# A change to a kernel

A Trainium2 kernel in Tile for eight cores. Each change is traced through the code before it is run; then its result is given, and at the end why.

## The inputs

From the reference program:

~~~python
kernel_name = 'mk_recurrent_d1_jaxref_r8_b58ba0'
_drawn_inputs = setup_float32
def setup_float32(seed: int=0):
    np.random.seed(seed)
    _w = jnp.asarray
    def _L0_attn_setup():
        import jax, jax.numpy as jnp
        import numpy as np
        EMBED_DIM = 256
        NUM_HEADS = 32
        HEAD_DIM = EMBED_DIM // NUM_HEADS
        BATCH = 2
        SEQ_LEN = 256
        key = jax.random.key(0)
        ks = jax.random.split(key, 5)
        scale = 1.0 / np.sqrt(EMBED_DIM)
        x = jax.random.normal(ks[0], (BATCH, SEQ_LEN, EMBED_DIM), dtype=jnp.float32)
        Wq = jax.random.normal(ks[1], (EMBED_DIM, EMBED_DIM), dtype=jnp.float32) * scale
        Wk = jax.random.normal(ks[2], (EMBED_DIM, EMBED_DIM), dtype=jnp.float32) * scale
        Wv = jax.random.normal(ks[3], (EMBED_DIM, EMBED_DIM), dtype=jnp.float32) * scale
        Wo = jax.random.normal(ks[4], (EMBED_DIM, EMBED_DIM), dtype=jnp.float32) * scale
        return {'x': x, 'Wq': Wq, 'Wk': Wk, 'Wv': Wv, 'Wo': Wo}
    _L0_attn_in = _L0_attn_setup()
    def _L0_ffn_setup():
        import jax, jax.numpy as jnp
        import numpy as np
        N_GROUP = 8
        TOPK_GROUP = 3
        TOP_K = 6
        ROUTED_SCALE = 1.0
        key = jax.random.key(0)
        ks = jax.random.split(key, 8)
        B, S, H, I, E = (2, 256, 256, 128, 32)
        SI = 2 * I
        s = 0.02
        return {'hidden_states': jax.random.normal(ks[0], (B, S, H), jnp.float32), 'gate_weight': jax.random.normal(ks[1], (E, H), jnp.float32) * s, 'w1': jax.random.normal(ks[2], (E, I, H), jnp.float32) * s, 'w2': jax.random.normal(ks[3], (E, H, I), jnp.float32) * s, 'w3': jax.random.normal(ks[4], (E, I, H), jnp.float32) * s, 'sw1': jax.random.normal(ks[5], (SI, H), jnp.float32) * s, 'sw2': jax.random.normal(ks[6], (H, SI), jnp.float32) * s, 'sw3': jax.random.normal(ks[7], (SI, H), jnp.float32) * s}
    _L0_ffn_in = _L0_ffn_setup()
    _d = {'L0_attn_x': _L0_attn_in['x'], 'L0_attn_Wq': _L0_attn_in['Wq'], 'L0_attn_Wk': _L0_attn_in['Wk'], 'L0_attn_Wv': _L0_attn_in['Wv'], 'L0_attn_Wo': _L0_attn_in['Wo'], 'L0_ffn_gate_weight': _L0_ffn_in['gate_weight'], 'L0_ffn_w1': _L0_ffn_in['w1'], 'L0_ffn_w2': _L0_ffn_in['w2'], 'L0_ffn_w3': _L0_ffn_in['w3'], 'L0_ffn_sw1': _L0_ffn_in['sw1'], 'L0_ffn_sw2': _L0_ffn_in['sw2'], 'L0_ffn_sw3': _L0_ffn_in['sw3']}
    _x0 = _d['L0_attn_x']
    _d['L0_attn_x'] = jax.random.normal(jax.random.fold_in(jax.random.key(0), 1), (8, 512, 256), dtype=_x0.dtype)
    del _x0
    return _d
def setup_float32(seed=0):
    import zlib
    import numpy as np
    out = dict(_drawn_inputs(seed))
    spreads = {}
    factors = {'L0_attn_Wq': 7.196,
     'L0_attn_Wk': 7.267,
     'L0_attn_Wv': 7.167,
     'L0_attn_Wo': 7.189,
     'L0_ffn_gate_weight': 8.0,
     'L0_ffn_w1': 8.0,
     'L0_ffn_w2': 8.0,
     'L0_ffn_w3': 8.0,
     'L0_ffn_sw1': 7.606,
     'L0_ffn_sw2': 7.551,
     'L0_ffn_sw3': 7.53}
    for name, (base, spread) in spreads.items():
        noise = np.random.default_rng([zlib.crc32(name.encode()), seed]).standard_normal(out[name].shape)
        drawn = base * np.exp(spread * noise) if base else spread * noise
        out[name] = jnp.asarray(drawn.astype(out[name].dtype))
    for name, factor in factors.items():
        out[name] = (out[name] * factor).astype(out[name].dtype)
    return out
def setup_inputs():
    return {k: jnp.asarray(v).astype(jnp.bfloat16) for k, v in setup_float32(0).items()}
~~~

## The kernel

This version passes the check below.

~~~python
import numpy as np
import concourse.bass as bass
import concourse.tile as tile
from concourse import mybir
from concourse.libnrt import PhysicalAddress
from concourse.masks import make_identity, make_upper_triangular
from concourse.replica_groups import get_dma_mask_from_physical, logical_to_physical_core_id
BF = mybir.dt.bfloat16
F32 = mybir.dt.float32
F32R = mybir.dt.float32r
ALU = mybir.AluOpType
ACT = mybir.ActivationFunctionType
X = mybir.AxisListType.X
GROUPS = [list(range(8))]
ALL = ("core_a", "core_b", "hbm")
def input_shard_spec():
    return {
        "L0_attn_x": (ALL, None, None),
        "L0_ffn_sw1": (ALL, None),
        "L0_ffn_sw2": (ALL, None),
        "L0_ffn_sw3": (ALL, None),
        "L0_attn_Wv": (ALL, None),
    }
ENG = mybir.EngineType
NTANH = 3
NDIRECT = 3
CAP = 128
def kernel(tc: tile.TileContext, ins: dict, outs: list) -> None:
    nc = tc.nc
    with tc.manual_schedule(engines={ENG.PE, ENG.Activation, ENG.DVE, ENG.Pool, ENG.SP}):
        _body(tc, nc, ins, outs[0])
def _body(tc, nc, ins, out):
    from contextlib import ExitStack
    x_d = ins["L0_attn_x"]
    act = nc.scalar.activation
    ISC = float(1.0 / np.sqrt(8.0))
    V, P_, T = nc.vector, nc.gpsimd, nc.tensor
    with ExitStack() as st:
        sb = st.enter_context(tc.sbuf_pool(name="sb", bufs=1))
        wk = st.enter_context(tc.sbuf_pool(name="wk", bufs=3))
        dr = st.enter_context(tc.tile_pool(name="dr", bufs=1, space=bass.MemoryType.DRAM))
        ps_m = st.enter_context(tc.psum_pool(name="ps_m", bufs=1))
        ps_h = st.enter_context(tc.psum_pool(name="ps_h", bufs=2))
        ps_y = st.enter_context(tc.psum_pool(name="ps_y", bufs=1))
        def S(name, shape, dt=BF):
            return sb.tile(shape, dt, name=name)
        gw = S("gw", [32, 256])
        xb = S("xb", [128, 4, 256])
        w1n = S("w1n", [128, 4, 256])
        w3n = S("w3n", [128, 4, 256])
        w2n = S("w2n", [128, 4, 2, 128])
        wq, wkk, wo = [S(n, [128, 2, 256]) for n in ("wq", "wkk", "wo")]
        sw1, sw3, sw2, wv = [S(n, [32, 256]) for n in ("sw1", "sw3", "sw2", "wv")]
        ones = S("ones", [128, 128])
        ident = S("ident", [128, 128])
        identr = S("identr", [128, 128], F32R)
        zer = S("zer", [128, 256])
        scr = S("scr", [128, 1], F32)
        epst = S("epst", [128, 1], F32)
        wsend = S("wsend", [128, 4, 768])
        wt = S("wt", [128, 4, 8, 768])
        wall = [wt[:, c] for c in range(4)]
        wa0, wb0 = wt[:, 0, :, 0:512], wt[:, 0, :, 512:768]
        ssend = S("ssend", [128, 8, 32])
        sall = S("sall", [128, 8, 8, 32])
        shT = S("shT", [128, 8, 256])
        s_sb = S("s_sb", [128, 4, 256])
        pieces = [(0, 2), (2, 2)]
        osb = [S(f"osb{i}", [128, n, 256]) for i, (j0, n) in enumerate(pieces)]
        oall = [S(f"oall{i}", [128, 8 - i, n, 256]) for i, (j0, n) in enumerate(pieces)]
        pid = nc.sync.partition_id()
        ld = nc.sync.dma_start
        for j in (0, 2):
            nc.scalar.dma_start(out=xb[:, j : j + 2], in_=x_d[0, :, :].rearrange("(p j) e -> p j e", j=4)[:, j : j + 2])
        nc.scalar.dma_start(out=gw[:], in_=ins["L0_ffn_gate_weight"][:, :])
        w1v = ins["L0_ffn_w1"].rearrange("(c r) i h -> i r c h", r=8)[:, bass.ds(pid, 1)].rearrange("i r c h -> i (r c) h")
        w3v = ins["L0_ffn_w3"].rearrange("(c r) i h -> i r c h", r=8)[:, bass.ds(pid, 1)].rearrange("i r c h -> i (r c) h")
        w2v = ins["L0_ffn_w2"].rearrange("(c r) (k p) i -> p r c k i", r=8, p=128)[:, bass.ds(pid, 1)].rearrange("p r c k i -> p (r c) k i")
        def ldw(ld, a, b):
            ld(out=w1n[:, a:b], in_=w1v[:, a:b])
            ld(out=w3n[:, a:b], in_=w3v[:, a:b])
            for e in range(a, b):
                ld(out=w2n[:, e], in_=w2v[:, e])
        def ldk(t, key):
            ld(out=t[:], in_=ins[key].rearrange("(k p) f -> p k f", p=128))
        ldw(ld, 0, 1)
        ldw(ld, 1, 2)
        ldw(ld, 2, 3)
        for t, key in ((sw1, "L0_ffn_sw1"), (sw3, "L0_ffn_sw3"), (sw2, "L0_ffn_sw2"), (wv, "L0_attn_Wv")):
            ld(out=t[:], in_=ins[key][:, :])
        ldk(wkk, "L0_attn_Wk")
        ldk(wq, "L0_attn_Wq")
        cc = st.enter_context(tc.collective(
            replica_groups=GROUPS, shared_outs=[w[:] for w in [wt, sall] + oall], sems=16))
        V.memset(zer[:], 0.0)
        V.memset(scr[:], 1.0)
        V.memset(ones[:], 1.0)
        V.memset(epst[:], 1e-5)
        act(out=scr[:], in_=scr[:], func=ACT.Sqrt)
        make_identity(nc, ident[:])
        tri = S("tri", [128, 128])
        make_upper_triangular(nc, tri[:], diag=False)
        iota = S("iota", [128, 256, 2])
        iota1 = S("iota1", [128, 256])
        P_.iota(iota1[:], pattern=[[1, 256]], base=0, channel_multiplier=0, allow_small_or_imprecise_dtypes=True)
        P_.tensor_copy(out=iota[:], in_=iota1[:].unsqueeze(2).to_broadcast([128, 256, 2]))
        P_.tensor_copy(out=identr[:], in_=ident[:])
        slot = S("slot", [128, 1], F32)
        P_.iota(slot[:], pattern=[[0, 1]], base=0, channel_multiplier=1, allow_small_or_imprecise_dtypes=True)
        def warm(n, wps):
            for _ in range(n):
                T.matmul(wps[:], zer[:, 0:128], zer[:], start=True, stop=True)
        rr = [0]
        def hp(shape, dt, name):
            rr[0] += 1
            k = rr[0] % 3
            if k == 0:
                return mp(shape, dt, name)
            return ps_h.tile(shape, dt, name=name, tag=("h1", "h3")[k - 1])
        def cp(eng, o, i):
            if eng is nc.scalar:
                eng.copy(out=o, in_=i)
            else:
                eng.tensor_copy(out=o, in_=i)
        def transposes(blocks, dst, eng, name, alloc=None, shape=None):
            n = len(blocks)
            w = blocks[0].shape[0]
            p = (alloc or hp)([128, n, w], BF, name)
            for q, b in enumerate(blocks):
                T.transpose(p[:, q, :], b, ident[:w, :w])
            cp(eng, dst, p[:].rearrange("p (k j) t -> p k j t", j=shape[2]) if shape else p[:])
        mk = [0, 2]
        def mp(shape, dt, name):
            mk[0] += 1
            if mk[1] == 0:
                return ps_m.tile(shape, dt, name=name, tag="m1")
            if mk[1] == 3:
                return ps_m.tile(shape, dt, name=name, tag="m0") if mk[0] % 2 else ya(shape, dt, name)
            return ps_m.tile(shape, dt, name=name, tag=f"m{mk[0] % mk[1]}")
        def ya(shape, dt, name):
            return ps_y.tile(shape, dt, name=name, tag="ya")
        def yb(shape, dt, name):
            return ps_y.tile(shape, dt, name=name, tag="yb")
        pk = [1]
        def pp(shape, dt, name):
            pk[0] += 1
            return (yb if pk[0] % 2 else mp)(shape, dt, name)
        gT = S("gT", [128, 2, 32])
        xrT = S("xrT", [128, 2, 512])
        def e_xrT(jp):
            transposes([xb[:, j, k * 128 : (k + 1) * 128] for k in range(2) for j in (jp, jp + 1)],
                       xrT[:, :, jp * 128 : jp * 128 + 256].rearrange("p k (j t) -> p k j t", j=2), nc.scalar, f"xrp{jp}",
                       shape=[128, 2, 2, 128])
        e_xrT(0)
        transposes([gw[:, q * 128 : (q + 1) * 128] for q in range(2)], gT[:], nc.scalar, "gTp")
        e_xrT(2)
        st6 = S("st6", [128, 4, 6], F32)
        mv = S("mv", [128, 4, 2], F32)
        for j in range(4):
            V.bn_stats(out=st6[:, j, :], in_=xb[:, j, :])
        for j in range(4):
            V.bn_aggr(out=mv[:, j, :], in_=st6[:, j, :])
        rstd = S("rstd", [128, 4], F32)
        std = S("std", [128, 4], F32)
        act(out=std[:], in_=mv[:, :, 1], func=ACT.Sqrt, bias=epst[:])
        def wblocks(c):
            b = [w1n[:, c, k * 128 : (k + 1) * 128] for k in range(2)]
            b += [w3n[:, c, k * 128 : (k + 1) * 128] for k in range(2)]
            return b + [w2n[:, c, k, :] for k in range(2)]
        def weights(c, eng, alloc=None, q0=0):
            transposes(wblocks(c)[q0:], wsend[:, c, q0 * 128 :].rearrange("p (q i) -> p q i", i=128), eng, f"wp{c}", alloc)
        winc = [None] * 6
        def wsendout(c):
            d, src = {0: (wa0, wsend[:, 0, 0:512]), 4: (wb0, wsend[:, 0, 512:768]),
                      5: (sall[:].rearrange("p r q i -> p r (q i)"), ssend[:].rearrange("p q i -> p (q i)"))}.get(
                          c) or (wall[c], wsend[:, c, :])
            winc[c] = cc.remote_dma_broadcast_einops(d, src, remote_sem=cc.sems[c], repeat="R p f -> S p R f")
        def wwait(c):
            dst = {0: wa0, 4: wb0, 5: sall[:]}[c] if c in (0, 4, 5) else wall[c]
            cc.wait_inc(cc.sems[c], winc[c], acquire=[dst])
            if c == 5:
                for a, b in ((0, 4), (6, 8)):
                    P_.tensor_copy(out=shT[:, a:b].rearrange("p q (r i) -> p q r i", r=8),
                                   in_=sall[:, :, a:b].rearrange("p r q i -> p q r i"))
        xc = S("xc", [128, 3, 256], F32)
        P_.tensor_tensor(out=xc[:], in0=xb[:, 1:4, :], in1=mv[:, 1:4, 0:1].to_broadcast([128, 3, 256]),
                         op=ALU.subtract)
        b0 = wblocks(0)
        wp0a = hp([128, 4, 128], BF, "wp0a")
        for q in range(4):
            T.transpose(wp0a[:, q, :], b0[q], ident[:])
        gs_ps = yb([128, 1, 32], F32, "gs_ps")
        for k in range(2):
            T.matmul(gs_ps[:, 0, :], ones[:], gT[:, k, :], start=(k == 0), stop=(k == 1))
        mg = S("mg", [128, 4, 32], F32)
        V.tensor_tensor(out=mg[:], in0=gs_ps[:].to_broadcast([128, 4, 32]),
                        in1=mv[:, :, 0:1].to_broadcast([128, 4, 32]), op=ALU.mult)
        cp(nc.scalar, wsend[:, 0, 0:512].rearrange("p (q i) -> p q i", q=4), wp0a[:])
        lg_ps = hp([128, 4, 32], F32, "lg_ps")
        for j in range(4):
            for k in range(2):
                T.matmul(lg_ps[:, j, :], xrT[:, k, j * 128 : (j + 1) * 128], gT[:, k, :],
                         start=(k == 0), stop=(k == 1))
        transposes(b0[4:], wsend[:, 0, 512:768].rearrange("p (q i) -> p q i", q=2), nc.scalar, "wp0b")
        act(out=scr[:], in_=scr[:], func=ACT.Exp)
        wsendout(0)
        wsendout(4)
        w1_ps = ya([128, 4, 128], BF, "w1_ps")
        for q, b in enumerate(wblocks(1)[:4]):
            T.transpose(w1_ps[:, q, :], b, ident[:])
        wps2 = yb([128, 256], F32, "wps2")
        warm(1, wps2)
        w2_ps = ps_m.tile([128, 8, 128], BF, name="w2_ps", tag="m0")
        for q, b in enumerate(wblocks(1)[4:]):
            T.transpose(w2_ps[:, 6 + q, :], b, ident[:])
        def w2_blocks(a, b):
            for q in range(a, b):
                T.transpose(w2_ps[:, q, :], wblocks(2)[q], ident[:])
        w2_blocks(0, 2)
        xnb = S("xnb", [128, 4, 256])
        def e_xnb(j):
            V.tensor_scalar(out=xnb[:, j, :], in0=xb[:, j, :], scalar1=mv[:, j, 0:1], scalar2=rstd[:, j : j + 1],
                            op0=ALU.subtract, op1=ALU.mult)
        nmr = S("nmr", [128, 1], F32)
        L = S("L", [128, 4, 32], F32)
        V.tensor_tensor(out=L[:], in0=lg_ps[:], in1=mg[:], op=ALU.subtract)
        V.reciprocal(out=rstd[:], in_=std[:])
        xnr = S("xnr", [128, 4, 256], F32R)
        xnT = S("xnT", [128, 2, 512])
        P_.tensor_tensor(out=xnr[:, 1:4, :], in0=xc[:], in1=rstd[:, 1:4].unsqueeze(2).to_broadcast([128, 3, 256]),
                         op=ALU.mult)
        wq32 = S("wq32", [128, 2, 256], F32R)
        wk32 = S("wk32", [128, 2, 256], F32R)
        gm = S("gm", [128, 4, 8], F32)
        V.tensor_reduce(out=gm[:].rearrange("p j g -> p (j g)"),
                        in_=L[:].rearrange("p j (g q) -> p (j g) q", q=4), axis=X, op=ALU.max)
        V.scalar_tensor_tensor(out=nmr[:], in0=mv[:, 1, 0:1], scalar=-1.0, in1=rstd[:, 1:2], op0=ALU.mult, op1=ALU.mult)
        act(out=xnb[:, 1, :], in_=xb[:, 1, :], func=ACT.Identity, bias=nmr[:], scale=rstd[:, 1:2])
        g8 = S("g8", [128, 4, 8], F32)
        for j in range(4):
            V.max(out=g8[:, j, :], in_=gm[:, j, :])
        ex = S("ex", [128, 4, 32], F32)
        msk = S("msk", [128, 4, 8])
        V.tensor_tensor(out=msk[:], in0=gm[:], in1=g8[:, :, 2:3].to_broadcast([128, 4, 8]), op=ALU.is_ge)
        nb = S("nb", [128, 4], F32)
        V.scalar_tensor_tensor(out=nb[:], in0=g8[:, :, 0], scalar=-1.0, in1=rstd[:], op0=ALU.mult, op1=ALU.mult)
        zz = S("zz", [128, 4], F32)
        rank_ps = ps_m.tile([128, 4, 8], F32, name="rank_ps", tag="m1")
        T.matmul(rank_ps[:].rearrange("p j g -> p (j g)"), tri[:], msk[:].rearrange("p j g -> p (j g)"),
                 start=True, stop=False, skip_group_check=True)
        for j in (1, 3):
            T.matmul(rank_ps[:, j, :], ones[:], msk[:, j - 1, :], start=False, stop=True, skip_group_check=True)
        w2_blocks(2, 4)
        warm(1, wps2)
        w2_blocks(4, 6)
        def e_ex(j):
            act(out=ex[:, j, :], in_=L[:, j, :], func=ACT.Exp, bias=nb[:, j : j + 1], scale=rstd[:, j : j + 1],
                accum_out=zz[:, j : j + 1])
        for j in range(2):
            e_ex(j)
        cp(nc.scalar, wsend[:, 1, 0:512].rearrange("p (q i) -> p q i", q=4), w1_ps[:])
        ind = S("ind", [128, 4, 8], F32)
        V.tensor_tensor(out=ind[:], in0=gm[:], in1=g8[:, :, 2:3].to_broadcast([128, 4, 8]), op=ALU.is_lt)
        e_xnb(0)
        posb = S("posb", [128, 2, 8, 2])
        for h in range(2):
            V.scalar_tensor_tensor(out=posb[:, h].rearrange("p g j -> p j g"), in0=ind[:, 2 * h : 2 * h + 2, :],
                                   scalar=1000.0, in1=rank_ps[:, 2 * h : 2 * h + 2, :], op0=ALU.mult, op1=ALU.add)
        Gt = S("Gt", [128, 2, 8, 128, 2])
        Sg = S("Sg", [128, 2, 8, 2, 128])
        pos_d = dr.tile([2, 16, 128], BF, name="pos_d")
        posT = S("posT", [32, 128])
        def e_pos():
            ps = ps_m.tile([32, 128], BF, name="pos_ps", tag="m1")
            T.transpose(ps[:], posb[:].rearrange("p h g j -> p (h g j)"), ident[:])
            V.tensor_copy(out=posT[:], in_=ps[:])
            ld(out=pos_d[:].rearrange("h r t -> (h r) t"), in_=posT[:])
        def pos_all(half, g0=0, g1=8, ld=ld):
            ld(out=Sg[:, half, g0:g1].rearrange("p g j t -> p (g j) t"),
               in_=pos_d[half, 2 * g0 : 2 * g1].partition_broadcast(128))
        def e_Sg(half, g0, g1):
            v = Sg[:, half, g0:g1].rearrange("p g j t -> p (g j t)")
            V.tensor_scalar(out=v, in0=v, scalar1=slot[:, 0:1], scalar2=None, op0=ALU.is_equal)
        def onehots(half, g0, g1):
            V.tensor_tensor(out=Gt[:, half, g0:g1],
                            in0=iota[:, 0:128, :].unsqueeze(1).to_broadcast([128, g1 - g0, 128, 2]),
                            in1=posb[:, half, g0:g1, :].unsqueeze(2).to_broadcast([128, g1 - g0, 128, 2]),
                            op=ALU.is_equal)
        onehots(0, 0, 2)
        ml = S("ml", [128, 4, 32], F32)
        V.scalar_tensor_tensor(
            out=ml[:].rearrange("p j (g q) -> p (j g) q", q=4),
            in0=ind[:].rearrange("p j g -> p (j g)").unsqueeze(2).to_broadcast([128, 32, 4]),
            scalar=-1e30, in1=L[:].rearrange("p j (g q) -> p (j g) q", q=4), op0=ALU.mult, op1=ALU.add)
        e_pos()
        V.tensor_scalar(out=xnr[:, 0, :], in0=xb[:, 0, :], scalar1=mv[:, 0, 0:1], scalar2=rstd[:, 0:1],
                        op0=ALU.subtract, op1=ALU.mult)
        m8 = S("m8", [128, 4, 8], F32)
        for j in range(4):
            V.max(out=m8[:, j, :], in_=ml[:, j, :])
        xg = S("xg", [128, 16, 2, 128])
        csl = S("csl", [128, 2, 32])
        csl1 = S("csl1", [128, 4])
        dg = {i: S(f"dg{i}", [128, 4, 128]) for i in (1, 2)}
        cT = S("cT", [32, 2, 128])
        ce_d = dr.tile([2, 32, 128], BF, name="ce_d")
        cebc = S("cebc", [128, 64, 128])
        def gather(ps, half, onehot_of):
            for k in range(2):
                for jj in range(2):
                    T.matmul(ps[:, k, :], xnb[:, half * 2 + jj, k * 128 : (k + 1) * 128], onehot_of(jj),
                             start=(jj == 0), stop=(jj == 1))
        def prep_x(half, gs, eng=None, alloc=None):
            n = len(gs)
            ps = (alloc or pp)([128, n, 2, 128], F32, "xg_ps")
            for i, g in enumerate(gs):
                gather(ps[:, i], half, lambda jj: Gt[:, half, g, :, jj])
            cp(eng or nc.scalar, xg[:, half * 8 + gs[0] : half * 8 + gs[0] + n], ps[:])
        prep_x(0, [0, 1], nc.scalar, hp)
        e_ex(2)
        e_ex(3)
        sel = S("sel", [128, 4, 32], F32)
        ss = S("ss", [128, 4], F32)
        den = S("den", [128, 4], F32)
        comb = S("comb", [128, 4, 32])
        def e_sel(j):
            V.scalar_tensor_tensor(out=sel[:, j, :], in0=ml[:, j, :], scalar=m8[:, j, 5:6], in1=ex[:, j, :],
                                   op0=ALU.is_ge, op1=ALU.mult, accum_out=ss[:, j : j + 1])
        def e_den(js):
            V.scalar_tensor_tensor(out=den[:, js], in0=zz[:, js], scalar=1e-20, in1=ss[:, js], op0=ALU.mult, op1=ALU.add)
        def e_recip(js):
            V.reciprocal(out=den[:, js], in_=den[:, js])
        def e_comb(js):
            V.tensor_tensor(out=comb[:, js, :], in0=sel[:, js, :], in1=den[:, js].unsqueeze(2).to_broadcast([128, 2, 32]),
                            op=ALU.mult)
        first, second = slice(0, 2), slice(2, 4)
        e_sel(0)
        e_sel(1)
        e_den(first)
        onehots(1, 0, 2)
        e_recip(first)
        e_comb(first)
        e_sel(2)
        e_sel(3)
        e_den(second)
        P_.tensor_copy(out=xnb[:, 2:4, :], in_=xnr[:, 2:4, :])
        G = S("G", [128, 2, 256], F32R)
        def e_ce(half, eng, alloc=mp):
            tiles = [(half, g) for g in range(8)] + ([(1, 0)] if half == 0 else [])
            n = len(tiles)
            ps = alloc([128, n, 4], F32, "csl_ps")
            for i, (hf, g) in enumerate(tiles):
                for jj in range(2):
                    T.matmul(ps[:, i, :], Gt[:, hf, g, :, jj], comb[:, hf * 2 + jj, 4 * g : 4 * g + 4],
                             start=(jj == 0), stop=(jj == 1))
            cp(eng, csl[:].rearrange("p h c -> p (h c)")[:, half * 32 : half * 32 + 4 * n], ps[:].rearrange("p g q -> p (g q)"))
            if half == 0:
                diag(dg[2], csl[:, 1, 0:4])
        def diag(dst, c):
            P_.tensor_tensor(out=dst[:], in0=ident[:].unsqueeze(1).to_broadcast([128, 4, 128]),
                             in1=c.unsqueeze(2).to_broadcast([128, 4, 128]), op=ALU.mult)
        def e_c(g):
            ps = ya([128, 4], F32, "c_ps")
            for jj in range(2):
                T.matmul(ps[:], Gt[:, 0, g, :, jj], comb[:, jj, 4 * g : 4 * g + 4], start=(jj == 0), stop=(jj == 1))
            cp(V, csl1[:], ps[:])
            diag(dg[1], csl1[:])
        def e_ceT(half, eng, alloc=mp):
            ps = alloc([32, 128], BF, "cT_ps")
            T.transpose(ps[:], csl[:, half], ident[:])
            cp(eng, cT[:, half], ps[:])
            ld(out=ce_d[half], in_=cT[:, half])
            for lo, hi in ((4, 16), (16, 32)) if half else ((8, 12), (12, 16)):
                ld(out=cebc[:, half * 32 + lo : half * 32 + hi, :], in_=ce_d[half, lo:hi, :].partition_broadcast(128))
        def e_ce2():
            nc.scalar.dma_start(out=cebc[:, 16:32, :], in_=ce_d[0, 16:32, :].partition_broadcast(128))
            pos_all(0, 4, 8, nc.scalar.dma_start)
            ldk(wo, "L0_attn_Wo")
        def e_gate():
            P_.tensor_copy(out=gate[:], in_=zrow[:, 0:1])
            wsendout(2)
        def e_w2():
            cp(V, wsend[:, 2, :].rearrange("p (q i) -> p q i", q=6), w2_ps[:, 0:6])
            mk[0], mk[1] = 1, 2
        def e_w1():
            cp(nc.scalar, wsend[:, 1, 512:768].rearrange("p (q i) -> p q i", q=2), w2_ps[:, 6:8])
            wsendout(1)
            P_.tensor_copy(out=wk32[:], in_=wkk[:])
            P_.tensor_copy(out=wq32[:], in_=wq[:])
        def e_xnT():
            ps = mp([128, 2, 4, 128], BF, "xnT_ps")
            for k in range(2):
                for j in range(4):
                    T.transpose(ps[:, k, j, :], xnb[:, j, k * 128 : (k + 1) * 128], ident[:])
            cp(V, xnT[:].rearrange("p k (j t) -> p k j t", j=4), ps[:])
        G_ps = yb([128, 2, 256], F32, "G_ps")
        for eb in range(2):
            for n, j in enumerate((1, 2, 3, 0)):
                T.matmul(G_ps[:, eb, :], xnr[:, j, eb * 128 : (eb + 1) * 128], xnr[:, j, :],
                         start=(n == 0), stop=(n == 3))
        M = S("M", [128, 2, 256], F32R)
        ldw(ld, 3, 4)
        A = S("A", [128, 2, 256])
        smax = S("smax", [128, 2], F32)
        gate = S("gate", [128, 1], F32)
        zrow = S("zrow", [128, 2], F32)
        att = {}
        def e_ssend():
            ps = ya([128, 8, 32], BF, "ssp")
            for q in range(8):
                src = (sw1, sw3, sw2, wv)[q // 2]
                T.transpose(ps[:, q, :], src[:, (q % 2) * 128 : (q % 2 + 1) * 128], ident[:32, :32])
            cp(nc.scalar, ssend[:], ps[:])
            wsendout(5)
            pos_all(0, 0, 4, nc.scalar.dma_start)
        def e_M():
            M_ps = yb([128, 2, 256], F32, "M_ps")
            for eb in range(2):
                for k in range(2):
                    T.matmul(M_ps[:, eb, :], G[:, k, eb * 128 : (eb + 1) * 128], wk32[:, k, :],
                             start=(k == 0), stop=(k == 1))
            e_ceT(0, nc.scalar)
            cp(nc.scalar, M[:], M_ps[:])
        def e_S():
            S_ps = yb([128, 2, 256], F32, "S_ps")
            for eb in range(2):
                for k in range(2):
                    T.matmul(S_ps[:, eb, :], wq32[:, k, eb * 128 : (eb + 1) * 128], M[:, k, :],
                             start=(k == 0), stop=(k == 1))
            V.tensor_reduce(out=smax[:], in_=S_ps[:], axis=X, op=ALU.max)
            V.tensor_scalar(out=smax[:], in0=smax[:], scalar1=-ISC, scalar2=None, op0=ALU.mult)
            att["S"] = S_ps
        def e_exp():
            S_ps = att["S"]
            for eb in range(2):
                act(out=A[:, eb, :], in_=S_ps[:, eb, :], func=ACT.Exp, bias=smax[:, eb : eb + 1], scale=ISC,
                    accum_out=zrow[:, eb : eb + 1])
        SH = -1
        def units(g):
            if g == SH:
                return [([shT[:, k, q * 128 : (q + 1) * 128] for k in range(2)],
                         [shT[:, 2 + k, q * 128 : (q + 1) * 128] for k in range(2)],
                         sall[:, :, 4 + q, :]) for q in range(2)]
            r = []
            for q in range(4):
                w = wt[:, g // 2, g % 2 * 4 + q, :]
                r.append(([w[:, k * 128 : (k + 1) * 128] for k in range(2)],
                          [w[:, 256 + k * 128 : 256 + (k + 1) * 128] for k in range(2)], w[:, 512:768]))
            return r
        def weigh(ps, g, half, onehot_of):
            for q in range(4):
                for jj in range(2):
                    j = half * 2 + jj
                    T.matmul(ps[:, q, :], comb[:, j, 4 * g + q : 4 * g + q + 1].to_broadcast([128, 128]),
                             onehot_of(jj), start=(jj == 0), stop=(jj == 1))
        def hidden(g, rhs, nk, cbc_of, tanh=False, mid=(), keep=False, pre=(), btw=()):
            us = units(g)
            nu = len(us)
            h1 = ps_h.tile([128, nu, nk], F32, name="h1", tag="h1")
            h3 = ps_h.tile([128, nu, nk], F32, name="h3", tag="h3")
            for q, (a, b, _) in enumerate(us):
                for k in range(2):
                    T.matmul(h1[:, q, :], a[k], rhs[k], start=(k == 0), stop=(k == 1))
            for q, (a, b, _) in enumerate(us):
                if q == 2:
                    for f in btw:
                        f()
                for k in range(2):
                    T.matmul(h3[:, q, :], b[k], rhs[k], start=(k == 0), stop=(k == 1))
            gt = wk.tile([128, nu, nk], BF, name="g", tag="g")
            h = hsb if keep else wk.tile([128, nu, nk], BF, name="h", tag="h")
            if tanh:
                th = wk.tile([128, nu, nk], F32, name="th", tag="th")
                act(out=th[:], in_=h1[:], func=ACT.Tanh, scale=0.5)
                V.scalar_tensor_tensor(out=gt[:], in0=th[:], scalar=1.0, in1=h1[:], op0=ALU.add, op1=ALU.mult)
            else:
                act(out=gt[:], in_=h1[:], func=ACT.Silu)
            for f in pre:
                f()
            cbc = cbc_of()
            for f in mid:
                f()
            if cbc is None:
                V.tensor_tensor(out=h[:], in0=h3[:], in1=gt[:], op=ALU.mult)
                return h, lambda: None
            u = wk.tile([128, nu, nk], BF, name="u", tag="u")
            V.tensor_tensor(out=u[:], in0=h3[:], in1=cbc, op=ALU.mult)
            return h, lambda: V.tensor_tensor(out=h[:], in0=u[:], in1=gt[:], op=ALU.mult)
        ys, yt = [None, None], [None]
        steps = ([(0, 0), (1, 0), (0, 1), (2, 0), (3, 0), (SH, 0), (SH, 1)] + [(g, 0) for g in range(4, 8)]
                 + [(g, 1) for g in range(1, 8)])
        hsb = S("hsb", [128, 2, 256])
        def front(i):
            g, half = steps[i]
            if g == SH:
                return hidden(g, [xnT[:, k, half * 256 : half * 256 + 256] for k in range(2)], 256, lambda: None, keep=half == 1)
            def cbc_of():
                if i < NDIRECT:
                    ps = mp([128, 4, 128], F32, "cb_ps")
                    if i:
                        for q in range(4):
                            T.matmul(ps[:, q, :], ones[:], dg[i][:, q, :], start=True, stop=True)
                    else:
                        weigh(ps, g, half, lambda jj: Gt[:, half, g, :, jj])
                    cb = wk.tile([128, 4, 128], BF, name="cb", tag="cb")
                    act(out=cb[:], in_=ps[:], func=ACT.Copy, scale=0.5 if i < NTANH else 1.0)
                    return cb[:]
                r0 = (half * 8 + g) * 4
                return cebc[:, r0 : r0 + 4, :]
            return hidden(g, [xg[:, half * 8 + g, k, :] for k in range(2)], 128, cbc_of, tanh=i < NTANH,
                          mid=mids.get(i, []), pre=pres.get(i, []), btw=[lambda: e_c(1), lambda: onehots(0, 2, 4), lambda: e_recip(second)] if i == 0 else [])
        ygb = [S(f"ygb{g}", [128, 256]) for g in range(8)]
        def reduce(g, half, h, alloc):
            yg_ps = alloc([128, 256], F32, "yg_ps")
            us = units(g)
            for q in range(4):
                T.matmul(yg_ps[:], h[:, q, :], us[q][2], start=(q == 0), stop=(q == 3))
            yg = ygb[g] if half else wk.tile([128, 256], BF, name="yg", tag="yg")
            cp(nc.scalar, yg[:], yg_ps[:])
            return yg
        def scatter(half, yg, slots, jjs=(0, 1)):
            first = ys[half] is None
            if first and half:
                mk[1] = 1
                b = ps_m.tile([128, 256], F32, name="yl", tag="m1")
                ys[1] = [yb([128, 256], F32, "y")[:], b[:]]
                V.memset(b[:], 0.0)
            elif first:
                y = ya([128, 2, 256], F32, "y")
                ys[0] = [y[:, 0, :], y[:, 1, :]]
                yt[0] = y
            for jj in jjs:
                T.matmul(ys[half][jj], slots(jj), yg, start=first and jj == 0, stop=False,
                         skip_group_check=True)
        def back(i, h):
            g, half = steps[i]
            if g != SH:
                yg = reduce(g, half, h, mp)
                if half == 0 or g >= 1:
                    pend_s.append((i, yg))
                return
            if half == 0:
                shared(half, h)
        def shared(half, h, jjs=(0, 1)):
            us = units(SH)
            for jj in jjs:
                for q in range(2):
                    T.matmul(ys[half][jj], h[:, q, jj * 128 : (jj + 1) * 128], us[q][2], start=False, stop=False,
                             skip_group_check=True)
        def pop_s():
            i, yg = pend_s.pop(0)
            g, half = steps[i]
            do_scatter(g, half, yg, (0,) if half else (0, 1))
            if half:
                pend_j.append((g, yg))
        def pop_j(n):
            for _ in range(n):
                g, yg = pend_j.pop(0)
                do_scatter(g, 1, yg, (1,))
        def do_scatter(g, half, yg, jjs=(0, 1)):
            scatter(half, yg[:], lambda jj: Sg[:, half, g, jj, :], jjs)
        I32 = mybir.dt.int32
        ov = S("ov", [128, 8, 2, 2], F32)
        ovm = S("ovm", [128, 9], F32)
        ovb = S("ovb", [128, 9])
        flag = S("flag", [1, 9], I32)
        def e_over():
            for h in range(2):
                V.scalar_tensor_tensor(out=ov[:, :, h].rearrange("p g j -> p j g"), in0=ind[:, 2 * h : 2 * h + 2, :],
                                       scalar=-2000.0, in1=posb[:, h].rearrange("p g j -> p j g"),
                                       op0=ALU.mult, op1=ALU.add)
            V.tensor_reduce(out=ovm[:, 0:8], in_=ov[:].rearrange("p g h j -> p g (h j)"), axis=X, op=ALU.max)
            V.tensor_reduce(out=ovm[:, 8:9], in_=ovm[:, 0:8], axis=X, op=ALU.max)
            V.tensor_scalar(out=ovb[:], in0=ovm[:], scalar1=127.5, scalar2=None, op0=ALU.is_ge)
        def e_flag():
            ps = mp([1, 9], F32, "flag_ps")
            T.matmul(ps[:], ones[:, 0:1], ovb[:], start=True, stop=True)
            V.tensor_copy(out=flag[:], in_=ps[:])
        def e_load():
            att["flag"] = load_flag(flag[0:1, 8:9])
        def load_flag(f):
            return nc.values_load(f, engines=[ENG.PE, ENG.Activation, ENG.DVE, ENG.Pool, ENG.SP], min_val=0, max_val=128)
        G1, x1, s1 = [S(n, [128, 2, 128]) for n in ("G1", "x1", "s1")]
        gt1, u1, hh1 = [S(n, [128, 4, 128]) for n in ("gt1", "u1", "hh1")]
        yg1 = S("yg1", [128, 256])
        pos1 = S("pos1", [128, 2, 2], F32)
        comb1 = S("comb1", [128, 4, 4])
        c1 = S("c1", [128, 4], F32)
        def e_hint():
            tc.mark_branch_hint_location("rest", engines=[ENG.PE, ENG.Activation, ENG.DVE, ENG.Pool, ENG.SP])
        def e_rest():
            h1 = ps_h.tile([128, 4, 128], F32, name="h1", tag="h1")
            h3 = ps_h.tile([128, 4, 128], F32, name="h3", tag="h3")
            pm = mp([128, 4, 128], F32, "rest_ps")
            for t in (h1, h3, pm):
                V.tensor_copy(out=t[:, 0, 0:1], in_=zer[:, 0:1])
            pflat = pm[:, 0:2, :].rearrange("p a f -> p (a f)")
            with tc.If(att["flag"] > 0, label="rest"):
                with tc.For_i(0, 8) as g:
                    here = load_flag(flag[0:1, bass.ds(g, 1)])
                    with tc.If(here > 0):
                        V.tensor_copy(out=wsend[:], in_=wt[:].rearrange("p c (k q) f -> p (c k) q f", q=4)
                                      [:, bass.ds(g, 1)].rearrange("p o q f -> p (o q) f"))
                        V.tensor_copy(out=pos1[:], in_=posb[:, :, bass.ds(g, 1), :].rearrange("p h o j -> p h (o j)"))
                        V.tensor_copy(out=comb1[:], in_=comb[:].rearrange("p j (g q) -> p j g q", q=4)
                                      [:, :, bass.ds(g, 1), :].rearrange("p j o q -> p j (o q)"))
                        for half in range(2):
                            for jj in range(2):
                                V.tensor_scalar(out=G1[:, jj, :], in0=iota[:, 128:256, 0], scalar1=pos1[:, half, jj : jj + 1],
                                                scalar2=None, op0=ALU.is_equal)
                            gather(pm[:, 0:2, :], half, lambda jj: G1[:, jj, :])
                            for jj in range(2):
                                T.matmul(pm[:, 2 + jj, :], G1[:, jj, :], ident[:], start=True, stop=True)
                            cp(nc.scalar, x1[:], pm[:, 0:2, :])
                            cp(nc.scalar, s1[:], pm[:, 2:4, :])
                            for jj in range(2):
                                T.matmul(pm[:, 0, 0:4], G1[:, jj, :], comb1[:, half * 2 + jj, :], start=(jj == 0), stop=(jj == 1))
                            cp(nc.scalar, c1[:], pm[:, 0, 0:4])
                            for k in range(2):
                                T.matmul(h1[:], x1[:, k, :], wsend[:, :, k * 128 : (k + 1) * 128], start=(k == 0), stop=(k == 1))
                            for k in range(2):
                                T.matmul(h3[:], x1[:, k, :], wsend[:, :, 256 + k * 128 : 256 + (k + 1) * 128],
                                         start=(k == 0), stop=(k == 1))
                            act(out=gt1[:], in_=h1[:], func=ACT.Silu)
                            V.tensor_tensor(out=u1[:], in0=h3[:], in1=c1[:].unsqueeze(2).to_broadcast([128, 4, 128]), op=ALU.mult)
                            V.tensor_tensor(out=u1[:], in0=u1[:], in1=gt1[:], op=ALU.mult)
                            for q in range(4):
                                T.matmul(pm[:, q, :], u1[:, q, :], ident[:], start=True, stop=True)
                            cp(nc.scalar, hh1[:], pm[:])
                            for q in range(4):
                                T.matmul(pflat, hh1[:, q, :], wsend[:, q, 512:768], start=(q == 0), stop=(q == 3))
                            cp(nc.scalar, yg1[:], pflat)
                            scatter(half, yg1[:], lambda jj: s1[:, jj, :])
        oinc = []
        def finish(half):
            j0, nt = pieces[half]
            gl = wk.tile([128, nt, 256], BF, name="gl", tag="gl")
            z = wk.tile([128, nt, 256], BF, name="z", tag="z")
            if half == 0:
                act(out=gl[:], in_=yt[0][:], func=ACT.Silu)
                P_.tensor_tensor(out=z[:], in0=gl[:], in1=s_sb[:, 0:2, :], op=ALU.mult)
                P_.tensor_tensor(out=osb[0][:], in0=z[:], in1=xb[:, 0:2, :], op=ALU.add)
            else:
                cols = [slice(0, 128), slice(128, 256)]
                for jj in range(2):
                    for c in cols:
                        act(out=gl[:, jj, c], in_=ys[1][jj][:, c], func=ACT.Silu)
                    for c in cols:
                        V.tensor_tensor(out=z[:, jj, c], in0=gl[:, jj, c], in1=s_sb[:, 2 + jj, c], op=ALU.mult)
                    for c in cols:
                        V.tensor_tensor(out=osb[1][:, jj, c], in0=z[:, jj, c], in1=xb[:, 2 + jj, c], op=ALU.add)
            if half == 0:
                oinc.append(cc.remote_dma_broadcast_einops(
                    oall[0][:], osb[0][:], remote_sem=cc.sems[6], repeat="R p a f -> S p R a f"))
                cc.wait_inc(cc.sems[6], oinc[0], acquire=[oall[0][:]])
            else:
                send_last()
        def route(core, target):
            p, q = logical_to_physical_core_id(core), logical_to_physical_core_id(target)
            return get_dma_mask_from_physical(p, q), PhysicalAddress.from_phys(q)
        def send_last():
            for arm in tc.SwitchCoreId([ENG.Pool], n=128):
                rank = arm.logical % 8
                first = arm.logical - rank
                mask, to = route(arm.logical, first)
                if rank != 0:
                    P_.memset(oall[1][:], 0.0)
                    for jj in range(2):
                        cc.remote_dma(oall[1][:, rank - 1, jj], osb[1][:, jj], remote_sem=cc.sems[7 + jj],
                                      pid=to.pnc, routing_id=arm.pa.rid, dma_engine_mask=mask)
                else:
                    for jj in range(2):
                        inc = sum(bin(route(first + r, first)[0]).count("1") for r in range(1, 8))
                        cc.wait_inc(cc.sems[7 + jj], inc, acquire=[oall[1][:, :, jj]])
        wos = S("wos", [128, 2, 256])
        P = S("P", [128, 2, 256])
        Rt = S("Rt", [128, 2, 256])
        def e_wos():
            V.reciprocal(out=zrow[:], in_=zrow[:])
            for eb in range(2):
                V.tensor_scalar(out=wos[:, eb, :], in0=wo[:, eb, :], scalar1=zrow[:, eb : eb + 1],
                                scalar2=None, op0=ALU.mult)
        def e_P():
            P_ps = yb([128, 2, 256], F32, "P_ps")
            for fb in range(2):
                for k in range(2):
                    T.matmul(P_ps[:, fb, :], A[:, k, fb * 128 : (fb + 1) * 128], wos[:, k, :],
                             start=(k == 0), stop=(k == 1))
            cp(nc.scalar, P[:], P_ps[:])
        def e_R():
            R_ps = mp([128, 2, 256], F32, "R_ps")
            for eb in range(2):
                for k in range(2):
                    T.matmul(R_ps[:, eb, :], shT[:, 6 + k, eb * 128 : (eb + 1) * 128], P[:, k, :], start=(k == 0), stop=(k == 1))
            cp(nc.scalar, Rt[:], R_ps[:])
        def e_s(js):
            n = len(js)
            s_ps = mp([128, n, 256], F32, "s_ps")
            for i, j in enumerate(js):
                for k in range(2):
                    T.matmul(s_ps[:, i, :], xnT[:, k, j * 128 : (j + 1) * 128], Rt[:, k, :],
                             start=(k == 0), stop=(k == 1))
            cp(nc.scalar, s_sb[:, js[0] : js[0] + n, :], s_ps[:])
        def send(c, eng, alloc=mp):
            weights(c, eng, alloc)
            wsendout(c)
        wwait(0)
        wwait(4)
        mids = {0: [lambda: cp(nc.scalar, G[:], G_ps[:])], 2: [e_S]}
        pres = {0: [e_w1]}
        hooks = {
            1: [lambda: prep_x(0, [2, 3], alloc=ya), lambda: prep_x(1, [0, 1], alloc=yb)],
            2: [lambda: wwait(5)],
            3: [e_xnT, e_ce2],
            4: [lambda: prep_x(0, [4, 5], alloc=yb), lambda: send(3, nc.scalar)],
            5: [e_wos, lambda: wwait(2), e_over],
            6: [e_P, lambda: e_ce(1, V), e_flag],
            7: [lambda: e_ceT(1, V), lambda: pos_all(1), lambda: prep_x(0, [6, 7]), lambda: wwait(3)],
            8: [e_R, e_load],
            9: [lambda: e_s([0, 1])],
            10: [e_hint, lambda: prep_x(1, [2, 3])],
            11: [lambda: prep_x(1, [4, 5])],
            14: [lambda: prep_x(1, [6, 7], alloc=ya)],
            15: [lambda: e_s([2])],
        }
        ends = {1: [lambda: e_ce(0, nc.scalar, ya), e_M, e_w2, e_ssend, lambda: wwait(1)], 2: [e_exp, e_gate]}
        late = {
            0: [lambda: onehots(0, 4, 8), lambda: e_comb(second)],
            2: [lambda: e_Sg(0, 0, 4)],
            3: [lambda: onehots(1, 2, 8)],
            6: [lambda: e_Sg(0, 4, 8)],
            11: [lambda: e_Sg(1, 0, 4)],
            13: [lambda: e_Sg(1, 4, 8)],
        }
        mk[1] = 0
        pend_b, pend_s, pend_j = [], [], []
        for i in range(len(steps)):
            h, product = front(i)
            if i == 13:
                finish(0)
            if i == 14:
                mk[0], mk[1] = 0, 3
            for f in hooks.get(i, []):
                f()
            product()
            for f in late.get(i, []):
                f()
            if i == 12:
                do_scatter(0, 1, ygb[0], (0,))
                pend_j.append((0, ygb[0]))
            while len(pend_s) > (2 if i < 4 else 0):
                pop_s()
            while len(pend_b) > (1 if i >= 16 else 0):
                back(*pend_b.pop(0))
            for f in ends.get(i, []):
                f()
            pend_b.append((i, h))
            if i == 12:
                e_rest()
        back(*pend_b.pop(0))
        shared(1, hsb, (0,))
        while pend_s[1:]:
            pop_s()
        back(*pend_b.pop(0))
        pop_s()
        e_s([3])
        pop_j(2)
        pop_s()
        pop_j(6)
        shared(1, hsb, (1,))
        finish(1)
        ov_ = out.rearrange("r (p j) e -> p r j e", j=4)
        nc.sync.dma_start(out=ov_[:, :, 0:2], in_=oall[0][:])
        for jj in range(2):
            (nc.scalar if jj else nc.sync).dma_start(out=ov_[:, 0, 2 + jj], in_=osb[1][:, jj])
        for jj in range(2):
            (nc.scalar if jj else nc.sync).dma_start(out=ov_[:, 1:8, 2 + jj], in_=oall[1][:, :, jj])
~~~

## The check

Each version is built for the chip and then run in the instruction-level simulator with its race detector on. The run must end, and the outputs must be finite and agree with the reference within bounds. A version can fail by a data race, a semaphore race, a deadlock, NaN or inf, wrong values, a read of memory that it has not written, or a refusal by the build. The simulator fills memory that was never written with NaN and refuses most reads of bytes that still belong to an earlier tile. Tile gives a tile its slot at its first write; tiles of one tag take their slots in the order in which the code first writes them, while other ready work may be reordered; a deadlock over slots is found when the kernel is built.

## Change 1, to the kernel above

~~~diff
--- before.py
+++ after.py
@@ -300,6 +300,10 @@
             V.max(out=m8[:, j, :], in_=ml[:, j, :])
         xg = S("xg", [128, 16, 2, 128])
         csl = S("csl", [128, 2, 32])
+        ixb = S("ixb", [128, 2, 8])
+        ixu = S("ixu", [128, 2, 8], mybir.dt.uint32)
+        xr = S("xr", [128, 16, 256])
+        x_r = [dr.tile([256, 256], BF, name=f"x_r{h}") for h in range(2)]
         csl1 = S("csl1", [128, 4])
         dg = {i: S(f"dg{i}", [128, 4, 128]) for i in (1, 2)}
         cT = S("cT", [32, 2, 128])
@@ -322,7 +326,7 @@
         sel = S("sel", [128, 4, 32], F32)
         ss = S("ss", [128, 4], F32)
         den = S("den", [128, 4], F32)
-        comb = S("comb", [128, 4, 32])
+        comb = S("comb", [128, 4, 8, 5])
         def e_sel(j):
             V.scalar_tensor_tensor(out=sel[:, j, :], in0=ml[:, j, :], scalar=m8[:, j, 5:6], in1=ex[:, j, :],
                                    op0=ALU.is_ge, op1=ALU.mult, accum_out=ss[:, j : j + 1])
@@ -331,8 +335,9 @@
         def e_recip(js):
             V.reciprocal(out=den[:, js], in_=den[:, js])
         def e_comb(js):
-            V.tensor_tensor(out=comb[:, js, :], in0=sel[:, js, :], in1=den[:, js].unsqueeze(2).to_broadcast([128, 2, 32]),
-                            op=ALU.mult)
+            for j in range(js.start, js.stop):
+                V.tensor_scalar(out=comb[:, j, :, 0:4], in0=sel[:, j, :].rearrange("p (g q) -> p g q", q=4),
+                                scalar1=den[:, j : j + 1], scalar2=None, op0=ALU.mult)
         first, second = slice(0, 2), slice(2, 4)
         e_sel(0)
         e_sel(1)
@@ -348,21 +353,41 @@
         def e_ce(half, eng, alloc=mp):
             tiles = [(half, g) for g in range(8)] + ([(1, 0)] if half == 0 else [])
             n = len(tiles)
-            ps = alloc([128, n, 4], F32, "csl_ps")
+            ps = alloc([128, n, 5], F32, "csl_ps")
             for i, (hf, g) in enumerate(tiles):
                 for jj in range(2):
-                    T.matmul(ps[:, i, :], Gt[:, hf, g, :, jj], comb[:, hf * 2 + jj, 4 * g : 4 * g + 4],
+                    T.matmul(ps[:, i, :], Gt[:, hf, g, :, jj], comb[:, hf * 2 + jj, g, :],
                              start=(jj == 0), stop=(jj == 1))
-            cp(eng, csl[:].rearrange("p h c -> p (h c)")[:, half * 32 : half * 32 + 4 * n], ps[:].rearrange("p g q -> p (g q)"))
+            cp(eng, csl[:].rearrange("p h c -> p (h c)")[:, half * 32 : half * 32 + 4 * n].rearrange("p (g q) -> p g q", q=4),
+               ps[:, :, 0:4])
+            cp(eng, ixb[:, half], ps[:, 0:8, 4])
             if half == 0:
                 diag(dg[2], csl[:, 1, 0:4])
+        def e_tok():
+            for j in range(4):
+                P_.iota(comb[:, j, :, 4], pattern=[[0, 8]], base=128 * (j % 2), channel_multiplier=1,
+                        allow_small_or_imprecise_dtypes=True)
+        def rows_out(half, ld=ld):
+            ld(out=x_r[half][:].rearrange("(j p) e -> p j e", p=128), in_=xnb[:, 2 * half : 2 * half + 2])
+        def rows_in(half, gs):
+            P_.tensor_copy(out=ixu[:, half, gs[0] : gs[-1] + 1], in_=ixb[:, half, gs[0] : gs[-1] + 1])
+            for g in gs:
+                P_.indirect_dma_start(out=xr[:, half * 8 + g, :], out_offset=None, in_=x_r[half][:],
+                                      in_offset=bass.IndirectOffsetOnAxis(ap=ixu[:, half, g : g + 1], axis=0))
+        def prep_r(half, gs, alloc=None):
+            n = len(gs)
+            ps = (alloc or pp)([128, n, 2, 128], BF, "xr_ps")
+            for i, g in enumerate(gs):
+                for k in range(2):
+                    T.transpose(ps[:, i, k, :], xr[:, half * 8 + g, k * 128 : (k + 1) * 128], ident[:])
+            cp(nc.scalar, xg[:, half * 8 + gs[0] : half * 8 + gs[0] + n], ps[:])
         def diag(dst, c):
             P_.tensor_tensor(out=dst[:], in0=ident[:].unsqueeze(1).to_broadcast([128, 4, 128]),
                              in1=c.unsqueeze(2).to_broadcast([128, 4, 128]), op=ALU.mult)
         def e_c(g):
             ps = ya([128, 4], F32, "c_ps")
             for jj in range(2):
-                T.matmul(ps[:], Gt[:, 0, g, :, jj], comb[:, jj, 4 * g : 4 * g + 4], start=(jj == 0), stop=(jj == 1))
+                T.matmul(ps[:], Gt[:, 0, g, :, jj], comb[:, jj, g, 0:4], start=(jj == 0), stop=(jj == 1))
             cp(V, csl1[:], ps[:])
             diag(dg[1], csl1[:])
         def e_ceT(half, eng, alloc=mp):
@@ -385,6 +410,7 @@
         def e_w1():
             cp(nc.scalar, wsend[:, 1, 512:768].rearrange("p (q i) -> p q i", q=2), w2_ps[:, 6:8])
             wsendout(1)
+            e_tok()
             P_.tensor_copy(out=wk32[:], in_=wkk[:])
             P_.tensor_copy(out=wq32[:], in_=wq[:])
         def e_xnT():
@@ -451,7 +477,7 @@
             for q in range(4):
                 for jj in range(2):
                     j = half * 2 + jj
-                    T.matmul(ps[:, q, :], comb[:, j, 4 * g + q : 4 * g + q + 1].to_broadcast([128, 128]),
+                    T.matmul(ps[:, q, :], comb[:, j, g, q : q + 1].to_broadcast([128, 128]),
                              onehot_of(jj), start=(jj == 0), stop=(jj == 1))
         def hidden(g, rhs, nk, cbc_of, tanh=False, mid=(), keep=False, pre=(), btw=()):
             us = units(g)
@@ -602,8 +628,7 @@
                         V.tensor_copy(out=wsend[:], in_=wt[:].rearrange("p c (k q) f -> p (c k) q f", q=4)
                                       [:, bass.ds(g, 1)].rearrange("p o q f -> p (o q) f"))
                         V.tensor_copy(out=pos1[:], in_=posb[:, :, bass.ds(g, 1), :].rearrange("p h o j -> p h (o j)"))
-                        V.tensor_copy(out=comb1[:], in_=comb[:].rearrange("p j (g q) -> p j g q", q=4)
-                                      [:, :, bass.ds(g, 1), :].rearrange("p j o q -> p j (o q)"))
+                        V.tensor_copy(out=comb1[:], in_=comb[:, :, bass.ds(g, 1), 0:4].rearrange("p j o q -> p j (o q)"))
                         for half in range(2):
                             for jj in range(2):
                                 V.tensor_scalar(out=G1[:, jj, :], in0=iota[:, 128:256, 0], scalar1=pos1[:, half, jj : jj + 1],
@@ -714,16 +739,19 @@
             3: [e_xnT, e_ce2],
             4: [lambda: prep_x(0, [4, 5], alloc=yb), lambda: send(3, nc.scalar)],
             5: [e_wos, lambda: wwait(2), e_over],
-            6: [e_P, lambda: e_ce(1, V), e_flag],
-            7: [lambda: e_ceT(1, V), lambda: pos_all(1), lambda: prep_x(0, [6, 7]), lambda: wwait(3)],
+            6: [e_P, lambda: e_ce(1, V), e_flag, lambda: e_x1()],
+            7: [lambda: e_ceT(1, V), lambda: pos_all(1), lambda: prep_r(0, [6, 7]), lambda: wwait(3)],
             8: [e_R, e_load],
             9: [lambda: e_s([0, 1])],
-            10: [e_hint, lambda: prep_x(1, [2, 3])],
-            11: [lambda: prep_x(1, [4, 5])],
-            14: [lambda: prep_x(1, [6, 7], alloc=ya)],
+            10: [e_hint, lambda: prep_r(1, [2, 3])],
+            11: [lambda: prep_r(1, [4, 5])],
+            14: [lambda: prep_r(1, [6, 7], alloc=ya)],
             15: [lambda: e_s([2])],
         }
-        ends = {1: [lambda: e_ce(0, nc.scalar, ya), e_M, e_w2, e_ssend, lambda: wwait(1)], 2: [e_exp, e_gate]}
+        def e_x1():
+            rows_out(1)
+            rows_in(1, [2, 3, 4, 5, 6, 7])
+        ends = {1: [lambda: e_ce(0, nc.scalar, ya), e_M, e_w2, e_ssend, lambda: wwait(1)], 2: [e_exp, e_gate, lambda: rows_out(0), lambda: rows_in(0, [6, 7])]}
         late = {
             0: [lambda: onehots(0, 4, 8), lambda: e_comb(second)],
             2: [lambda: e_Sg(0, 0, 4)],
~~~

### Trace

1. The hunks, in order.
- New SBUF tiles: `ixb` [128,2,8] bf16, `ixu` [128,2,8] uint32 and `xr` [128,16,256] bf16. New DRAM tiles: two `x_r` of [256,256].
- `comb` goes from [128,4,32] to [128,4,8,5].
- `e_comb` becomes one `tensor_scalar` per j into columns 0:4.
- `e_ce` takes five columns, and splits the result into `csl` and `ixb`.
- New functions `e_tok`, `rows_out`, `rows_in` and `prep_r`.
- `e_c`, `weigh` and `comb1` are re-indexed. `e_w1` calls `e_tok`.
- Hooks 6, 7, 10, 11 and 14, and `ends[2]`, are rewired. `e_x1` is defined after `hooks`.

2. Is the new index column written before it is read? `e_tok` runs in `e_w1`, which is `pres[0]`, inside `front(0)`. The first five-column read is `e_ce(0, ...)` in `ends[1]`. Columns 0:4 for j=2,3 come from `e_comb(second)` in `late[0]`, and `e_ce(0)` needs them for tile (1,0). `e_c(1)` and `weigh` read only 0:4 of j=0,1, which `e_comb(first)` wrote. Every byte has a writer first.

3. Are the token numbers right? For j=0..3 the base is 0, 128, 0, 128, plus the partition. `rows_out` stores through "(j p) e -> p j e", so token p of local j goes to row 128·j+p, which matches. The largest value is 255, exact in bf16, and each one-hot column picks at most one token, so the fp32 sum is exact. An empty slot gives row 0, but its combine weight in `cebc` is 0, so its `h` is 0 and it adds nothing.

4. Shapes in `e_ce`. For half 0, n=9: `ps` is 9·5·4 = 180 B, within one bank. `csl` flat 0:36 viewed as [9,4] matches `ps[:, :, 0:4]`; `ixb[:, 0]` [128,8] matches `ps[:, 0:8, 4]`. For half 1, n=8, flat 32:64. ScalarE and VectorE may read PSUM. The uint32 cast in `rows_in` is SBUF to SBUF on Pool, which is legal.

5. Does each gather precede its use? `ends[2]` issues rows 6,7 of half 0, and `prep_r(0, [6, 7])` reads them in hook 7; steps 9 and 10 consume the result. Hook 6 runs `e_ce(1, V)` and then `e_x1`, which gathers groups 2..7 of half 1; hooks 10, 11 and 14 read 2,3, then 4,5, then 6,7, used from steps 12, 14 and 16. `xr` rows 6, 7 and 10..15 are therefore written before their reads. `x_r` is a Tile DRAM tile in the same pool as `pos_d`, so the store-to-gather dependency goes through Tile's tracking of accesses. `e_x1` is bound before the loop calls its lambda.

6. `prep_r` layout and tags. Transposing `xr` [slot, feature] gives [feature, slot], the layout of `xg[:, ., k, :]`. The tile is 2·2·128·2 = 1024 B, and the output dtype equals the bf16 input, as a TensorE transpose needs. The `pp` calls occur in the same order as the removed `prep_x` calls, so the tag rotation (mp, yb, mp) is unchanged.

7. Is there room for `xr`? It takes 16·256·2 = 8192 B per partition, and no tile is removed. The total is near the limit, so it is added in bytes, with small tiles rounded to 32.
- `gw` 512, `xb` 2048, `w1n`/`w3n`/`w2n` 6144, `wq`/`wkk`/`wo` 3072, four `sw`/`wv` 2048: 13824.
- `ones`, `ident`, `identr`, `zer`, `scr`, `epst` 1600: 15424.
- `wsend` 6144, `wt` 49152: 70720.
- `ssend` 512, `sall` 4096, `shT` 4096, `s_sb` 2048: 81472.
- `osb` 2048, `oall` 8192+7168: 98880.
- `tri`, `iota`, `iota1`, `slot` 1824; `gT`, `xrT` 2176; statistics 192: 103072.
- `xc`, `mg` 3584; `xnb`, `nmr`, `L`, `xnr`, `xnT`, `wq32`, `wk32` 12832; routing smalls with `ex` 1088: 120576.
- `Gt`, `Sg` 16384; `posT`, `ml`, `m8` 896; `xg` 8192; `csl`, `csl1` 160; `dg` 2048; `cT` 512; `cebc` 16384: 165152.
- `sel`, `ss`, `den`, old `comb` 832; `G`, `M`, `A` 5120; `smax`, `zrow`, `gate` 96: 171200.
- `hsb`, `ygb` 5120; overflow smalls 288; the rest-branch tiles 5216; `wos`, `P`, `Rt` 3072: 184896.
- `wk` with `bufs=3`: g 1024, h 1024, th 2048, u 1024, cb 1024, yg 512, gl 1024, z 1024 is 8704, times 3 is 26112: 211008.

8. What is the limit? The Trainium skill (SBUF) gives 224 KiB active per partition less 16 KiB for the DMA-descriptor scratch, about 208 KiB, or 212992 B. The version before stood at 211008, which leaves 1984 B. The additions are 8192 for `xr`, 32 for `ixb`, 64 for `ixu` and 64 for `comb`, 8352 in all: 219360 B, over by 6368. Removing all the rounding would win back only a few hundred bytes.

9. Can two of these tiles share bytes? Each `S(name, ...)` gives its own name in `sb` with `bufs=1`, and the pool stays open until the `ExitStack` closes, so `xr` has a slot of its own. Could the scratch be spared? The new `P_.indirect_dma_start` is a GpSimd DMA, whose descriptor rings live in that carveout, so this version in particular needs it.

10. Weighing. The data flow traces cleanly: indices are exact, every read has a writer and the tags keep their order. The fault met first, on every schedule, is space: `xr` asks for 8 KiB where under 2 KiB remained. The build is expected to refuse the kernel for lack of SBUF. The remaining doubt is whether the allocator's real bound is the 208 KiB used here.

Verdict before the run: the build refuses it (chance of passing: 19 in 100).

### Result

The version was refused by the build.

~~~text
ValueError: Not enough space for pool "wk" with 25.5 kb per partition, max_allocated=0 in MemoryType.SB. There was 19.125 kb per partition left
Pool allocated at kernel.py:50
~~~

## Trying a fix

Steps 7 and 8 found this fault: step 7's 26112 B for `wk` is the message's 25.5 kb, against 19.125 kb left. The 6.375 kb shortage is 6528 B, near step 8's 6368 B. The repair must free that much; `xr`, at 8192 B, suffices if its rows use dead weight storage.

~~~diff
--- before.py
+++ after.py
@@ -303,5 +303,7 @@
         ixb = S("ixb", [128, 2, 8])
         ixu = S("ixu", [128, 2, 8], mybir.dt.uint32)
-        xr = S("xr", [128, 16, 256])
+        def xr(half, g):
+            n = g if half else g - 6
+            return (w1n, w3n)[n // 4][:, n % 4, :]
         x_r = [dr.tile([256, 256], BF, name=f"x_r{h}") for h in range(2)]
         csl1 = S("csl1", [128, 4])
@@ -373,5 +375,5 @@
             P_.tensor_copy(out=ixu[:, half, gs[0] : gs[-1] + 1], in_=ixb[:, half, gs[0] : gs[-1] + 1])
             for g in gs:
-                P_.indirect_dma_start(out=xr[:, half * 8 + g, :], out_offset=None, in_=x_r[half][:],
+                P_.indirect_dma_start(out=xr(half, g), out_offset=None, in_=x_r[half][:],
                                       in_offset=bass.IndirectOffsetOnAxis(ap=ixu[:, half, g : g + 1], axis=0))
         def prep_r(half, gs, alloc=None):
@@ -380,5 +382,5 @@
             for i, g in enumerate(gs):
                 for k in range(2):
-                    T.transpose(ps[:, i, k, :], xr[:, half * 8 + g, k * 128 : (k + 1) * 128], ident[:])
+                    T.transpose(ps[:, i, k, :], xr(half, g)[:, k * 128 : (k + 1) * 128], ident[:])
             cp(nc.scalar, xg[:, half * 8 + gs[0] : half * 8 + gs[0] + n], ps[:])
         def diag(dst, c):
~~~

Dropping `xr` frees 8192 B against 6528 B missing, leaving about 1.6 kb. The eight gathers get distinct rows of `w1n` and `w3n`. Rows 0 to 2 are transposed before `ends[2]`, and row 3 in hook 4, before `e_x1` in hook 6, so tracked accesses order each overwrite. The open risk is what the build hid: the indirect gather from `x_r`, the strided `iota` into `comb`, and slicing one gathered row twice. Chance of passing: 77 in 100.

The patched version passed the check.

The run confirms that the space suffices once `xr` has no tile: 8192 B returned against 6528 B short leaves 1664 B. The indirect gathers, the strided `iota` and the double slicing also passed; the patched version was not run on a chip. The patch cures the fault. It gives up separate storage: the gathers into row 3 of `w1n` and of `w3n` must follow the transposes of hook 4's `send(3, nc.scalar)`.

## Why change 1 failed

The deciding rule is that the SBUF pools open at the same time, each counted as the largest tile of every tag times its `bufs`, must together fit the usable part of one partition. That they must fit comes from the message, whose 25.5 kb for `wk` agrees with this counting; the figure of roughly 208 KiB is the Trainium skill's. Without the change's 8352 B, `wk` would have had 1824 B to spare, which is what protected the passing kernel. Only eight of the sixteen rows of `xr` were ever used.

On a chip. The build refuses this version, so no program exists and nothing reaches a chip.

The trace in hindsight. Steps 7 and 8 decided it, by the right cause: `xr`'s 8192 B against a spare of under 2 KiB. The listed tiles add up as written.

Step 8 is false in "over by 6368": the true figure is 6528 B. Its "which leaves 1984 B" should be 1824 B by the same message. The 160 B gap lies outside the tiles the trace listed; what holds it is not printed.

The result settles the doubt over the bound: 208 KiB agrees with the message to within those 160 B. Steps 2 to 6 found no fault in the data flow, and the pass of the patched version agrees with them, with the gathered rows stored in `w1n` and `w3n`. No second fault showed.

To carry over. When a change adds a full tile to a kernel whose SBUF is nearly full, sum the tiles of the open pools in bytes, with each tag counted once at its largest tile and multiplied by its `bufs`, and look for tiles already dead whose rows could serve.
